# A change to a kernel

A Trainium2 kernel in raw Bass. Each change is traced through the code before it is run; then its result is given, and at the end why.

## The inputs

The reference program's inputs, by name, type and shape:

~~~text
x: float32 [8, 512, 320]
ctx_768: float32 [8, 64, 192]
L0_xattn_n1_g: float32 [320]
L0_xattn_n1_b: float32 [320]
L0_xattn_q1: float32 [320, 320]
L0_xattn_k1: float32 [320, 320]
L0_xattn_v1: float32 [320, 320]
L0_xattn_o1_w: float32 [320, 320]
L0_xattn_o1_b: float32 [320]
L0_xattn_n2_g: float32 [320]
L0_xattn_n2_b: float32 [320]
L0_xattn_q2: float32 [320, 320]
L0_xattn_k2: float32 [192, 320]
L0_xattn_v2: float32 [192, 320]
L0_xattn_o2_w: float32 [320, 320]
L0_xattn_o2_b: float32 [320]
L0_xattn_n3_g: float32 [320]
L0_xattn_n3_b: float32 [320]
L0_xattn_ff_w1: float32 [320, 2560]
L0_xattn_ff_b1: float32 [2560]
L0_xattn_ff_w2: float32 [1280, 320]
L0_xattn_ff_b2: float32 [320]
L1_xattn_ln1_g: float32 [320]
L1_xattn_ln1_b: float32 [320]
L1_xattn_ln2_g: float32 [320]
L1_xattn_ln2_b: float32 [320]
L1_xattn_ln3_g: float32 [320]
L1_xattn_ln3_b: float32 [320]
L1_xattn_Wq1: float32 [320, 320]
L1_xattn_Wk1: float32 [320, 320]
L1_xattn_Wv1: float32 [320, 320]
L1_xattn_Wo1: float32 [320, 320]
L1_xattn_bo1: float32 [320]
L1_xattn_Wq2: float32 [320, 320]
L1_xattn_Wk2: float32 [192, 320]
L1_xattn_Wv2: float32 [192, 320]
L1_xattn_Wo2: float32 [320, 320]
L1_xattn_bo2: float32 [320]
L1_xattn_Wff1: float32 [320, 2560]
L1_xattn_bff1: float32 [2560]
L1_xattn_Wff2: float32 [1280, 320]
L1_xattn_bff2: float32 [320]
~~~

## The kernel

This version passes the check below. Parts that the changes do not touch are left out, as marked.

~~~python
from contextlib import ExitStack
import numpy as np
import concourse.bass as bass
from concourse import mybir
ALU = mybir.AluOpType
ACT = mybir.ActivationFunctionType
AX = mybir.AxisListType
F32, F32R, BF16 = mybir.dt.float32, mybir.dt.float32r, mybir.dt.bfloat16
P = 128
BATCH, TOK, D = 8, 512, 320
CTX_TOK, CTX_D = 64, 192
HEADS, DH = 20, 16
FF = 1280
TT = TOK // P
QUADS = HEADS // 4
NQ = BATCH * QUADS
FEAT_TILES = (128, 128, 64)
FFC = FF // P
VCOL = 32
ZCOL = 384
SHIFT = 96
# ... lines 22 to 25 left out
class Signals:
    def __init__(self, nc, ctx):
        self.nc, self.ctx, self.sems, self.past = nc, ctx, {}, {}
        self.used, self.spare = 0, []
# ... lines 30 to 37 left out
    def retire(self, names):
        for name in names:
            self.spare.append((self.sems.pop(name), self.past.pop(name)))
    def before(self, name):
        self[name]
        return self.past[name]
    def passed(self, name, n):
        self[name]
        self.past[name] += n
# ... lines 47 to 59 left out
def words(t):
    return t.bitcast(F32)
def rows(ap, start, n):
    return ap[bass.ds(start, n), :]
# ... lines 64 to 69 left out
class Quad:
    def __init__(self, it, c, per_turn=4):
        self.it, self.c, self.per_turn = it, c, per_turn
# ... lines 73 to 84 left out
def setup(nc, s, k):
    with nc.Block() as block:
        @block.gpsimd
        def _(pool):
# ... lines 89 to 100 left out
            for ab in range(2):
                last = SHIFT + 3 * ab + 2
# ... lines 103 to 126 left out
class Split:
    def __init__(self, nc, s, ctx, name, dram, over=None, by_row=False):
        self.dram, (self.K, self.N), self.by_row = dram, dram.shape, by_row
        self.full, self.rest = self.K // P, self.K % P
        assert self.rest in (0, 64)
        if over:
            assert self.full == over.full and self.N == over.N and self.rest <= over.rest
            self.hi, self.lo = over.hi, over.lo
            if self.rest:
                self.tail = over.tail
            return
        self.hi = ctx.enter_context(nc.sbuf_tensor(s.fresh(name + "_hi"), [P, self.full, self.N], F32R))
        self.lo = ctx.enter_context(nc.sbuf_tensor(s.fresh(name + "_lo"), [P, self.full, self.N], F32R))
        if self.rest:
            self.tail = ctx.enter_context(nc.sbuf_tensor(s.fresh(name + "_tail"), [P, self.N], F32R))
# ... lines 142 to 151 left out
class PoolLoader:
    CH = 3
    def __init__(self, nc, s, ctx, weights, W=320):
        self.s, self.W, self.jobs = s, W, weight_jobs(weights, self.CH, W)
        self.stage = ctx.enter_context(nc.sbuf_tensor(s.fresh("stage"), [P, 2, self.CH, self.W], F32))
        self.tail_hi = ctx.enter_context(nc.sbuf_tensor(s.fresh("tail_hi"), [P, 2, self.W], F32R))
        self.loaded = [f"pool_w_loaded{slot}" for slot in range(2)]
        self.counts = [s.before(x) for x in self.loaded]
        self.hi0, self.split0, self.tail0 = (s.before(x) for x in ("pool_hi_done", "pool_split", "pool_tail_lo"))
        self.tails = 0
    def start(self, pool, j):
# ... lines 163 to 175 left out
        if w.rest:
            for half in range(2):
                last = w.dram[w.full * P:w.K, n0:n0 + nn]
                pool.dma_start(st[64 * half:64 * half + 64, nch, 0:nn], by_row(last) if w.by_row else last
                               ).then_inc(loaded, 16)
                self.counts[j % 2] += 16
    def split(self, pool, j, count):
# ... lines 183 to 189 left out
        if w.rest:
            pool.tensor_tensor(w.tail[:, cols], st[:, nch, 0:nn], self.tail_hi[:, j % 2, 0:nn].bitcast(F32),
                               ALU.subtract).then_inc(self.s["pool_tail_lo"], 1)
# ... lines 193 to 195 left out
        pool.tensor_tensor(w.lo[:, c0:c0 + nch, cols], st[:, 0:nch, 0:nn], w.hi[:, c0:c0 + nch, cols].bitcast(F32),
                           ALU.subtract).then_inc(self.s["pool_split"], 1)
    def turn(self, pool, i):
# ... lines 199 to 201 left out
        if 1 <= i <= len(self.jobs):
            self.split(pool, i - 1, count)
    def passed(self):
        for name, count in zip(self.loaded, self.counts):
            self.s.passed(name, count - self.s.before(name))
# ... lines 207 to 212 stand in the diff
        self.tile = ctx.enter_context(nc.sbuf_tensor(s.fresh("early_bias"), [P, D], F32))
        self.loaded, self.added, self.n = s.before("bias_loaded"), s.before("bias_added"), 0
    def load(self, pool):
        pool.dma_start(self.tile[:, :], self.vec.rearrange("(o c) -> o c", o=1).broadcast_to([P, D])
                       ).then_inc(self.s["bias_loaded"], 16)
# ... lines 218 to 224 left out
    def passed(self):
        self.s.passed("bias_loaded", 16)
        self.s.passed("bias_added", self.n)
def product(pe, out, w, cols, act_hi, act_lo, tok, weight_moves):
# ... lines 229 to 234 left out
    for n, (wt, at) in enumerate(terms):
# ... lines 236 to 238 left out
class Opening:
    def __init__(self, nc, s, k, own, weights, weights1, K2, V2, K21, V21):
        def sb(name, shape, dt=F32):
            return own.enter_context(nc.sbuf_tensor(s.fresh(name), shape, dt))
        self.s, self.k = s, k
        self.weights, self.stores = [*weights, *weights1], (K2, V2, K21, V21)
        self.stage = [sb("ctx_stage", [P, w.full + 1, w.N]) for w in self.weights]
        self.tail_hi = sb("ctx_tail_hi", [P, len(self.weights), D], F32R)
        self.k_hi, self.k_lo = sb("k_hi", [P, 3, TOK], F32R), sb("k_lo", [P, 3, TOK], F32R)
        self.vpad = sb("ctx_vpad", [P, TT, HEADS, VCOL])
        self.k1, self.v1 = sb("k1", [P, 3, TOK]), sb("v1", [P, TT, D])
        self.nat = self.v1[:, :, 0:2 * P]
        self.hi, self.lo = sb("ctxT_hi", [P, 2, TOK], F32R), sb("ctxT_lo", [P, 2, TOK], F32R)
        self.n_loads = [3 if w.rest else 1 for w in self.weights]
        self.counts = {"x_first": 16, "x_loaded": 16 * (BATCH - 1), "c_loaded": 32, "c_w_hi": 4, "c_w_lo": 4,
                       "c_turned": 2, "c_hi": 2, "c_lo": 2, "c_prod": 14, "c_khi": 3, "c_out": 7, "c_out1": 7,
                       "c_vset": 2, "c_absmax": 1, "c_stored": 16 * 9, "c_v_stored": 16 * 9,
                       **{f"c_w_loaded{j}": 16 * n for j, n in enumerate(self.n_loads)}}
        self.at = {x: s.before(x) for x in self.counts}
    def take_banks(self, bank):
        self.bank = bank
    def wait(self, eng, name, count):
        eng.wait_ge(self.s[name], self.at[name] + count)
# ... lines 262 to 271 left out
    def load_weight(self, eng, j):
        w, st, loaded = self.weights[j], self.stage[j], self.s[f"c_w_loaded{j}"]
        eng.dma_start(st[:, 0:w.full, :], w.dram[0:w.full * P, :].rearrange("(c p) n -> p c n", p=P)).then_inc(loaded, 16)
        if w.rest:
            for half in range(2):
                eng.dma_start(st[64 * half:64 * half + 64, w.full, :], w.dram[w.full * P:w.K, :]).then_inc(loaded, 16)
    def store_keys(self, sp):
        s, (K2, V2, K21, V21) = self.s, self.stores
        for m, M in enumerate(FEAT_TILES):
            self.wait(sp, "c_out", m + 1)
            for K2part, t in zip(K2, (self.k_hi, self.k_lo)):
                dst = K2part.rearrange("(b f) t -> f b t", b=BATCH)[m * P:m * P + M]
                sp.dma_start(dst, words(t[0:M, m, :]).rearrange("p (b t) -> p b t", b=BATCH)).then_inc(s["c_stored"], 16)
# ... lines 285 to 287 left out
    def set_values(self, pool):
        s = self.s
        pool.memset(self.vpad[:, :, :, DH:VCOL], 0.0).then_inc(s["c_vset"], 1)
        self.wait(pool, "c_vset", 1)
        pool.memset(self.vpad[:, :, :, DH:DH + 1], 1.0).then_inc(s["c_vset"], 1)
    def store_values(self, pool):
        s, (K2, V2, K21, V21) = self.s, self.stores
        self.wait(pool, "c_vset", 2)
        for t in range(TT):
            self.wait(pool, "c_out", 3 + t + 1)
            for half in range(2):
                dst = V2.rearrange("(b h k) c -> b k h c", b=BATCH, h=HEADS)[2 * t + half]
                pool.dma_start(dst, self.vpad[64 * half:64 * half + 64, t, :, :]).then_inc(s["c_v_stored"], 16)
# ... lines 301 to 365 left out
    def vector_ahead(self, dve):
        for c in range(2):
            self.wait(dve, "c_hi", c + 1)
            dve.tensor_tensor(self.lo[:, c, :], self.bank[c][:, :], self.hi[:, c, :].bitcast(F32), ALU.subtract
                              ).then_inc(self.s["c_lo"], 1)
        self.second_part(dve, 1)
    def vector(self, dve, split):
        s, k = self.s, self.k
        dve.memset(k.ctx_amax[:, :, :], 0.0).then_inc(s["c_absmax"], 1)
        for m, M in enumerate(FEAT_TILES):
            self.wait(dve, "c_khi", m + 1)
            dve.tensor_tensor(self.k_lo[0:M, m, :], self.bank_of(m)[0:M, :], self.k_hi[0:M, m, :].bitcast(F32),
                              ALU.subtract).then_inc(s["c_out"], 1)
        self.wait(dve, "c_vset", 2)
        for t in range(TT):
            self.wait(dve, "c_prod", 3 + t + 1)
            dve.tensor_copy(self.vpad[:, t, :, 0:DH], self.bank_of(3 + t)[:, 0:D].rearrange("p (h c) -> p h c", c=DH)
                            ).then_inc(s["c_out"], 1)
        split(0)
        self.second_part(dve, 2)
        self.second_part(dve, 3)
        split(1)
        split(2)
        self.wait(dve, "c_absmax", 1)
        for m, M in enumerate(FEAT_TILES):
# ... lines 391 to 395 left out
    def passed(self):
        for name, n in self.counts.items():
            self.s.passed(name, n)
        for name in ("pool_w_loaded0", "pool_w_loaded1", "bias_loaded", "last_shares_stored"):
            self.s.before(name)
        self.s.retire([name for name in self.counts if name not in ("c_loaded", "c_v_stored")
# ... lines 402 to 408 stand in the diff
        has_o = wo is not None
        scale = [("scale", m) for m in range(3)] if recips is not None else []
        oT, oproj, zT = ([(x, m) for m in range(n)] for x, n in (("oT", 3), ("oproj", TT), ("zT", 3)))
        items = [] if main == "ff" else [(x, m) for x in main for m in range(TT if x == "v" else 3)]
# ... lines 413 to 433 left out
        if main == "ff":
            turns = ([] if by_feature else oT) + oproj + zT
            turned = {st: ("misc", n, len(turns)) for n, st in enumerate(turns)}
# ... lines 437 to 463 left out
        if has_o:
            attn = sb("attn_T", [P, 3, TOK]) if by_feature else sb("attn_nat", [P, TT, ZCOL])
            n_attn = 3 if by_feature else TT + 1
            if scale:
                n_attn, shares = 5, sb("shares", [2 * HEADS, TOK], F32R)
# ... lines 469 to 482 left out
        def two_banks(name):
            return [ctx.enter_context(nc.psum_tensor(s.fresh(f"{name}{i}"), [P, TOK], F32)) for i in range(2)]
# ... lines 485 to 489 left out
        at = {x: s.before(x) for x in (
            "d_const", "attn_in_loaded", "spread_set", "oT_split", "oT_hi_done", "bias2_added", "bn_done",
            "aggr_done", "stats_ready", "rstd_ready", "z_most", "z_ready", "hT_hi_done",
            "g_full", "a_full", "gelu_done", "ff_used", "ff_hi_done", "ff_split", "ffT_used", "y_drained",
            "out_full", "out_hi_done", "out_drained", "amax_done", "v_set", "amax_set", "final_stored", "next_bias_loaded", "w_hi_done", "w_lo_done", "w_loaded0",
            "w_loaded1", "w_loaded2")}
        for g in groups:
            at[g + "_full"], at[g + "_drained"] = s.before(g + "_full"), s.before(g + "_drained")
# ... lines 498 to 525 left out
        def loop(eng, step, between=None):
# ... lines 527 to 543 left out
        with nc.Block() as block:
            @block.sync
            def _(sp):
                def load_attn_T(b, split_b=None):
# ... lines 548 to 562 left out
                    for half in range(2):
                        sp.dma_start(attn[64 * half:64 * half + 64, 2, :], src[2 * P:D]).then_inc(s["attn_in_loaded"], 16)
                def load_attn(b, turned_b=None):
# ... lines 566 to 575 left out
                    last = rows(attn_in, b * (QUADS * TOK) + (QUADS - 1) * TOK, TOK).rearrange(
                        "(t p) c -> p t c", t=TT)
                    sp.dma_start(attn[:, :, D:ZCOL], last).then_inc(s["attn_in_loaded"], 16)
                def store_sample(b):
# ... lines 580 to 596 left out
                    if final is not None:
                        sp.wait_ge(s["y_drained"], at["y_drained"] + b * TT + 2 * TT)
                        dst = rows(final, b * TOK, TOK).rearrange("(t p) c -> p t c", p=P)
# ... lines 600 to 602 left out
                def load_w(j):
# ... lines 604 to 606 left out
                    for half in range(2):
                        sp.dma_start(w_stage[j][64 * half:64 * half + 64, w.full, :], w.dram[w.full * P:w.K, :]
                                     ).then_inc(s[f"w_loaded{j}"], 16)
                if opening:
                    opening.load_x(sp, 0)
                    opening.load_weight(sp, 0)
                    load_w(0)
                elif load:
# ... lines 615 to 619 left out
                for tile, vec in ((g_col, ln_g), (b_col, ln_b)):
                    sp.dma_start(tile[:, 0:2], vec[0:2 * P].rearrange("(c p) -> p c", p=P),
                                 allow_slow_non_contiguous=True).then_inc(s["d_const"], 16)
                    for half in range(2):
                        sp.dma_start(tile[64 * half:64 * half + 64, 2:3],
# ... lines 625 to 629 left out
                                 ).then_inc(s["d_const"], 16)
                if opening:
                    load_w(1)
                    load_w(2)
# ... lines 634 to 644 stand in the diff
                    store_sample(b)
                for b in range(BATCH - early, BATCH):
                    store_sample(b)
                for slot in range(SR if n_qk else 0):
# ... lines 649 to 653 left out
                if opening:
                    for name in ("c_stored", "c_v_stored"):
                        opening.wait(sp, name, opening.counts[name])
# ... lines 657 to 659 left out
            def _(pool):
                def set_v(pool):
                    pool.memset(vpad[:, :, :, DH:VCOL], 0.0).then_inc(s["v_set"], 1)
                    pool.wait_ge(s["v_set"], at["v_set"] + 1)
                    pool.memset(vpad[:, :, :, DH:DH + 1], 1.0).then_inc(s["v_set"], 1)
                def between(pool):
                    opening.load_weight(pool, 2)
                    opening.load_weight(pool, 3)
                    opening.store_values(pool)
                if opening:
                    opening.load_ctx(pool)
                    set_v(pool)
                    opening.set_values(pool)
                    opening.load_weight(pool, 1)
                elif n_v:
                    set_v(pool)
                def step(st, b, r):
                    if st[0] == "stats":
# ... lines 678 to 683 stand in the diff
                            loader.passed()
                    elif st[0] == "norm" and next_bias is not None:
                        wait_alone(pool, s, "z_ready", at["z_ready"] + b + 1)
                        x = k.x[:, bass.ds(b * TT, TT), :]
                        pool.tensor_tensor(x, x, next_tile[:, :].unsqueeze(1).broadcast_to([P, TT, D]), ALU.add)
                    elif st[0] == "norm" and main == "ff":
                        if isinstance(b, int) and b == 0:
# ... lines 691 to 697 left out
                if loader is None or main == "ff":
                    loop(pool, step, between if opening else None)
                else:
# ... lines 701 to 706 left out
                    loader.passed()
# ... lines 708 to 859 left out
            def _(dve):
                def second_part(j):
# ... lines 862 to 865 left out
                    dve.tensor_tensor(w.lo[:, :, :], w_stage[j][:, 0:w.full, :], w.hi[:, :, :].bitcast(F32),
                                      ALU.subtract).then_inc(s["w_lo_done"], 1)
# ... lines 868 to 874 left out
                if opening:
                    opening.wait(dve, "x_first", 16)
# ... lines 877 to 879 left out
                def step(st, b, r):
# ... lines 881 to 888 left out
                    elif kind == "oT":
# ... lines 890 to 892 left out
                        dve.tensor_tensor(oT_lo[:, m, :], src, oT_hi[:, m, :].bitcast(F32), ALU.subtract
# ... lines 894 to 898 left out
                    elif kind == "stats":
# ... lines 900 to 908 left out
                        if opening and isinstance(b, int) and b == 0:
                            opening.second_part(dve, 0)
                    elif kind == "norm":
                        dve.wait_ge(s["rstd_ready"], at["rstd_ready"] + b + 1)
                        for t in range(TT):
                            ins = dve.tensor_scalar(z[:, t, 0:D], xt(b, t), mv[:, t, 0:1], rstd[:, t:t + 1],
                                                    ALU.subtract, ALU.mult)
                            if not act_doubles:
# ... lines 917 to 922 stand in the diff
                            for j in range(3):
                                second_part(j)
                    elif kind == "zT":
                        dve.wait_ge(s["hT_hi_done"], at["hT_hi_done"] + b * 3 + m + 1)
                        dve.tensor_tensor(hT_lo[:, r % HR, m, :], h32[:, (r * 3 + m) % HB, :], hT_hi[:, r % HR, m, :].bitcast(F32), ALU.subtract
                                          ).then_inc(s[turned[st][0] + "_drained"], 1)
                    elif kind == "ff1":
# ... lines 930 to 934 left out
                        dve.tensor_tensor(ff_lo[:, m % 2, :], ff32[:, m % 2, :], ff_hi[:, m % 2, :].bitcast(F32),
                                          ALU.subtract).then_inc(s["ff_split"], 1)
# ... lines 937 to 941 left out
                    elif kind in ("q", "k"):
                        n = items.index(st)
                        M, bank, slot = FEAT_TILES[m], item_bank(n, r), n % SR
                        if layer == 0:
                            dve.wait_ge(s["out_hi_done"], at["out_hi_done"] + b * n_qk + n + 1)
                            slot_free(dve, "lo_stored", n, b)
                            dve.tensor_tensor(st_lo[0:M, slot, :], bank[0:M, :], st_hi[0:M, slot, :].bitcast(F32),
                                              ALU.subtract).then_inc(s["out_drained"], 1)
# ... lines 950 to 954 left out
                    elif kind == "v":
                        n = items.index(st)
                        bank, pad = item_bank(n, r), vpad[:, m, :, 0:DH]
# ... lines 958 to 968 left out
                def between(dve):
                    opening.vector(dve, second_part)
                    opening.wait(dve, "x_loaded", opening.counts["x_loaded"])
# ... lines 972 to 992 left out
def self_attention(nc, s, k, q, kk, v, out, recips, next_weights, bias):
# ... lines 994 to 996 left out
    HALF_ROWS = 64
    SHIFT_ROW = 3 * DH
    ROWS = SHIFT_ROW + 3
    with ExitStack() as ctx:
        def sb(name, shape, dt=F32):
            return ctx.enter_context(nc.sbuf_tensor(s.fresh(name), shape, dt))
# ... lines 1003 to 1011 left out
        sums, shares = (k.m_all[0:TT * HEADS, P * i:P * i + P] for i in range(2))
        share_hi, share_lo = (k.s_all[0:TT * HEADS, P * i:P * i + P].bitcast(F32R) for i in range(2))
# ... lines 1014 to 1018 left out
        at = {x: s.before(x) for x in (
            "a_first_set", "a_rows_set", "a_parts_set", "a_nat_full", "a_nat_free", "a_part_chain", "a_parts_ready",
            "a_turn_full", "a_turn_free", "a_pv_done", "a_o_copied", "a_recip", "a_sums_loaded", "a_recip_stored", "a_share_split",
            *(f"a_qk_loaded{u}" for u in range(RING)),
            *(f"a_{x}{r}" for x in ("shift_loaded", "v_loaded", "o_stored") for r in range(2)))}
        def wait(eng, name, count):
            if count > 0:
                eng.wait_ge(s[name], at[name] + count)
# ... lines 1027 to 1042 left out
        def load_rows(eng, n, stack, drams, which, halves):
            u = n % RING
            for slot, part in enumerate(which):
                src = rows(drams[part], n * 64, 64).rearrange("(pr ab r) t -> ab r pr t", pr=2, ab=2)
                for ab in halves:
# ... lines 1048 to 1064 stand in the diff
                    load_rows(sp, n, stack, drams, which, halves)
                def load_shift(n):
                    wait(sp, "a_turn_free", shift_use(n) + 1)
                    for pr in range(2):
                        for ab in range(2):
                            h, first = 2 * pr + ab, HALF_ROWS * ab + SHIFT_ROW
                            sp.dma_start(words(q_stack[first:first + 3, n % RING, pr, :]),
                                         words(shift_sb[3 * h:3 * h + 3, n % 2, :])
                                         ).then_inc(s[f"a_shift_loaded{n % 2}"], 16)
                load(0, q_stack, q, (0, 0, 1))
                wait(sp, "a_first_set", 2)
                load(0, k_stack, kk, (0, 1, 0), (1,))
                load(1, q_stack, q, (0, 0, 1))
                wait(sp, "a_rows_set", 2)
                load(1, k_stack, kk, (0, 1, 0))
                for n in range(-2, NQ + 2):
                    if exists(n + AHEAD):
                        if exists(n - 1):
                            wait(sp, "a_turn_free", use_of(n - 1, UNITS - 1) + 1)
                        load(n + AHEAD, q_stack, q, (0, 0, 1))
                    if exists(n + 1):
                        load_shift(n + 1)
                    if exists(n + AHEAD):
                        load(n + AHEAD, k_stack, kk, (0, 1, 0))
                    if exists(n - 2):
                        wait(sp, "a_o_copied", n - 1)
                        sp.dma_start(rows(out, (n - 2) * P, P), o_sb[:, n % 2, :]).then_inc(s[f"a_o_stored{n % 2}"], 16)
                    if exists(n - 3) and (n - 3) % QUADS == QUADS - 1:
                        load_sums(sp, (n - 3) // QUADS)
                    if exists(n - 6) and (n - 6) % QUADS == QUADS - 1:
                        store_shares(sp, (n - 6) // QUADS, "a_recip_stored")
# ... lines 1096 to 1101 left out
            def _(pe):
                def natural(n, tiles):
                    for t in tiles:
                        pr, qt, ab = t // 8, t % 8 // 2, t % 2
                        half = slice(HALF_ROWS * ab, HALF_ROWS * ab + SHIFT_ROW)
# ... lines 1107 to 1110 left out
                def transposed(n, j):
                    pr, kt, use = j // TT, j % TT, use_of(n, j)
                    wait(pe, "a_turn_free", use - 1)
                    for ab in range(2):
                        half = slice(HALF_ROWS * ab, HALF_ROWS * ab + ROWS)
# ... lines 1116 to 1153 left out
            def _(act):
                wait(act, "a_first_set", 2)
                load_rows(act, 0, k_stack, kk, (0, 1, 0), (0,))
                for n in range(-2, NQ + 2):
                    if exists(n - 2):
                        wait(act, "a_pv_done", n - 1)
                        wait(act, f"a_o_stored{n % 2}", 16 * (n // 2 - 1))
                        act.copy(o_sb[:, n % 2, :], o_ps[:, :]).then_inc(s["a_o_copied"], 1)
                    for j in range(UNITS):
                        if exists(n):
# ... lines 1164 to 1166 left out
                                wait(act, "a_pv_done", n - 1)
                            act.activation(probs[:, n % 2, 2 * pr:2 * pr + 2, kt, :], sT[use % 2][:, :, :], ACT.Exp,
                                           scale=DH ** -0.5).then_inc(s["a_turn_free"], 1)
                        if exists(n + 1) and j == 1:
# ... lines 1171 to 1178 stand in the diff
                    ins.then_inc(s["a_part_chain"], 1)
                    wait(pool, "a_part_chain", count)
                pool.memset(words(k_stack[64:P, 0, :, :]), 1.0).then_inc(s["a_first_set"], 1)
                pool.memset(words(k_stack[64:P, 1:, :, :]), 1.0).then_inc(s["a_rows_set"], 1)
# ... lines 1183 to 1195 stand in the diff
                    mine = neg_max[:, n % 2, :, :]
                    one, two, three = (parts[:, :, i:12:3] for i in range(3))
                    chained(pool.tensor_copy(one, mine), 3 * n + 1)
                    chained(pool.tensor_tensor(rest[:, :, :], mine, one, ALU.subtract), 3 * n + 2)
                    chained(pool.tensor_copy(two, rest[:, :, :]), 3 * n + 3)
# ... lines 1201 to 1225 stand in the diff
                            wait(dve, "a_parts_ready", n + 1)
                        wait(dve, "a_nat_full", 16 * (n + 2) + t + 1)
                        dve.tensor_reduce(neg_max[:, n % 2, qt, 2 * pr + ab:2 * pr + ab + 1],
# ... lines 1229 to 1247 stand in the diff
    HALF_ROWS = 64
    SHIFT_ROW = 3 * DH
    ROWS = SHIFT_ROW + 3
    TILES = 4 * TT
# ... lines 1252 to 1262 left out
    with ExitStack() as ctx:
# ... lines 1264 to 1271 left out
        counts = {
# ... lines 1273 to 1277 left out
            "e_sum_min": 1, "a_recip": 1, "e_recip_turned": 1, "e_recip_max": 1, "e_recip_spread": 1, "e_w_step": 1,
# ... lines 1279 to 1289 left out
        at = {name: s.before(name) for name in counts}
        def wait(eng, name, count):
            eng.wait_ge(s[name], at[name] + count)
        def load_part(eng, turn, stack, drams, loaded, groups=slice(0, PER)):
# ... lines 1294 to 1310 left out
        with ExitStack() as own:
# ... lines 1312 to 1330 left out
            with nc.Block() as block:
# ... lines 1332 to 1389 left out
                def _(pe):
# ... lines 1391 to 1397 left out
                    for n in range(NQ):
# ... lines 1399 to 1405 left out
                        for t in range(TILES):
                            i = n * TILES + t
                            pr, qt, ab = t // 8, t % 8 // 2, t % 2
                            half = slice(HALF_ROWS * ab, HALF_ROWS * ab + SHIFT_ROW)
# ... lines 1410 to 1415 left out
                def _(dve):
# ... lines 1417 to 1427 left out
                    dve.reciprocal(k.inv_step[:, :], k.step[:, :]).then_inc(s["e_inv_step"], 1)
# ... lines 1429 to 1521 left out
        with ExitStack() as own:
# ... lines 1523 to 1547 left out
            with nc.Block() as block:
                @block.sync
                def _(sp):
# ... lines 1551 to 1565 left out
                    for n in range(NQ + 2):
# ... lines 1567 to 1574 left out
                        if n >= 2:
                            wait(sp, "a_o_scaled", n - 1)
                            for h in range(4):
                                sp.dma_start(rows(out, (n - 2) * 64 + h * DH, DH), o_sb[(n - 2) % 4][VCOL * h:VCOL * h + DH, :]
                                             ).then_inc(s[f"a_o_stored{(n - 2) % 4}"], 16)
                    for r in range(4):
                        wait(sp, f"a_o_stored{r}", 64 * (NQ // 4))
                @block.tensor
                def _(pe):
                    def unit(u):
# ... lines 1585 to 1594 left out
                        for ab in range(2):
                            half = slice(HALF_ROWS * ab, HALF_ROWS * ab + ROWS)
# ... lines 1597 to 1613 left out
                    wait(pe, "a_recip", 1)
# ... lines 1615 to 1649 left out
                def _(dve):
                    def scale_output(n):
                        wait(dve, "a_pv_done", TT * (n + 1))
                        if n >= 4:
                            wait(dve, f"a_o_stored{n % 4}", 64 * (n // 4))
# ... lines 1655 to 1658 left out
                    dve.reciprocal(k.red[:, 1:2], k.red[:, 0:1]).then_inc(s["a_recip"], 1)
# ... lines 1660 to 1688 left out
        s.retire([name for name in counts if name.startswith(("a_", "e_"))])
def cross_attention(nc, s, k, q, kk, v, out, next_weights, bias):
    PER, LOOK, RING, KEYS = QUADS, 3, 8, 3
    QROWS = SHIFT
    ROWS = QROWS + 6
    N_Q, N_K, N_V = 3, 6, 2
    with ExitStack() as ctx:
        def sb(name, shape, dt=F32):
            return ctx.enter_context(nc.sbuf_tensor(s.fresh(name), shape, dt))
        def psum(name, shape):
            return ctx.enter_context(nc.psum_tensor(s.fresh(name), shape, F32))
# ... lines 1700 to 1735 left out
        at = {name: s.before(name) for name in counts}
        def wait(eng, name, count):
            if count > 0:
                eng.wait_ge(s[name], at[name] + count)
# ... lines 1740 to 1749 left out
        with nc.Block() as block:
# ... lines 1751 to 1880 left out
            def _(pool):
# ... lines 1882 to 1884 left out
                pool.memset(words(k_stack[:, 0]), 0.0).then_inc(s["x_first_cleared"], 1)
# ... lines 1886 to 1889 left out
                for n in range(NQ):
# ... lines 1891 to 1897 left out
                    pool.tensor_tensor(three, rest[:, :, :], two, ALU.subtract).then_inc(s["x_parts_ready"], 1)
# ... lines 1899 to 1903 left out
            def _(dve):
                def norm(n):
# ... lines 1906 to 1909 left out
                    dve.reciprocal(recip[:, r], o[:, :, :, DH]).then_inc(s["x_recip"], 1)
# ... lines 1911 to 1918 left out
                dve.memset(words(parts[:, :, :]), 0.0).then_inc(s["x_parts_set"], 1)
                wait(dve, "x_first_cleared", 1)
                select(slice(0, 1), "x_first_selected")
                dve.memset(words(k_stack[:, 1:]), 0.0).then_inc(s["x_cleared"], 1)
# ... lines 1923 to 1941 left out
def exact_cross_attention(nc, s, k, q, kk, v, out, next_weights):
# ... lines 1943 to 1949 left out
    ROWS = 3 * VH
# ... lines 1951 to 1958 left out
    with ExitStack() as ctx:
# ... lines 1960 to 1980 left out
        at = {name: s.before(name) for name in counts}
        def wait(eng, name, count):
            if count > 0:
                eng.wait_ge(s[name], at[name] + count)
        with ExitStack() as own:
# ... lines 1986 to 1995 left out
            with nc.Block() as block:
                @block.sync
                def _(sp):
# ... lines 1999 to 2008 left out
                    for half in range(2):
                        sp.dma_start(k_raw[64 * half:64 * half + 64, 2, :], kk[2 * P:D]).then_inc(s["y_k_loaded"], 16)
# ... lines 2011 to 2013 left out
                def _(pe):
                    def scores(bank, u, start):
                        tile, half = tile_of(u), half_of(u)
# ... lines 2017 to 2050 left out
                def _(dve):
# ... lines 2052 to 2083 left out
                    dve.reciprocal(k.inv_step[:, :], k.step[:, :]).then_inc(s["y_inv_step"], 1)
# ... lines 2085 to 2089 left out
                    dve.reciprocal(k.neg_inv_c, k.neg_c).then_inc(s["y_scal"], 1)
# ... lines 2091 to 2129 left out
                def _(pool):
# ... lines 2131 to 2134 left out
                    pool.affine_select(out=mask[:, :], in_=mask[:, :], compare_op=ALU.is_ge, fill=0.0, base=0,
                                       pattern=[[-DH, VH]], channel_multiplier=1).then_inc(s["y_masks"], 1)
                    wait(pool, "y_masks", 2)
                    pool.affine_select(out=mask[:, :], in_=mask[:, :], compare_op=ALU.is_ge, fill=0.0, base=DH - 1,
                                       pattern=[[DH, VH]], channel_multiplier=-1).then_inc(s["y_masks"], 1)
# ... lines 2140 to 2162 left out
        with ExitStack() as own:
# ... lines 2164 to 2175 left out
            with nc.Block() as block:
# ... lines 2177 to 2192 left out
                def _(pe):
                    def scores(u):
                        tile, half = tile_of(u), half_of(u)
# ... lines 2196 to 2208 left out
                    def products(u):
                        tile, half = tile_of(u), half_of(u)
# ... lines 2211 to 2268 left out
                def _(dve):
# ... lines 2270 to 2277 left out
                    dve.reciprocal(k.red[:, 1:2], k.red[:, 0:1]).then_inc(s["y_recip"], 1)
# ... lines 2279 to 2294 left out
                    for i in range(3):
# ... lines 2296 to 2299 left out
                        if i < 2:
                            wait(dve, "y_part", 3 * i + 3)
                            for m in range(3):
                                part, left = sides(m, i)
                                dve.tensor_tensor(left, left, part, ALU.subtract).then_inc(s["y_rest"], 1)
# ... lines 2305 to 2317 left out
def transformer(nc, inputs, out):
    with ExitStack() as ctx:
        s = Signals(nc, ctx)
        def sb(name, shape, dt=F32):
            return ctx.enter_context(nc.sbuf_tensor(name, shape, dt))
        def scratch(name, shape, dt=F32):
            return nc.dram_tensor(name, shape, dt).ap()
        class Kept:
# ... lines 2326 to 2337 left out
        F = BATCH * D
        self_out, self_shares = scratch("self_out", (NQ * P, TOK)), scratch("self_shares", (2 * BATCH * HEADS, TOK))
        self_out_T = scratch("self_out_T", (BATCH * D, TOK))
        cross_out = scratch("cross_out", (NQ * TOK, 4 * DH))
        cross_out_T = scratch("cross_out_T", (BATCH * D, TOK))
        w = {n[len("L0_xattn_"):]: a for n, a in inputs.items() if n.startswith("L0_xattn_")}
        q0, k0, q20 = ([scratch(f"{x}_{part}", (F, TOK)) for part in ("hi", "lo")] for x in ("q0", "k0", "q20"))
        v0 = scratch("v0", (NQ * TOK, 4 * VCOL))
        k20 = [scratch(f"k20_{part}", (F, CTX_TOK)) for part in ("hi", "lo")]
        v20 = scratch("v20", (NQ * 4 * CTX_TOK, VCOL))
        k21, v21 = scratch("k21", (D, TOK)), scratch("v21", (TOK, D))
        with ExitStack() as own:
            ws = [Split(nc, s, own, x, w[x]) for x in ("q1", "k1", "v1")]
            wk, wv = (Split(nc, s, own, x, w[x]) for x in ("k2", "v2"))
            wk1, wv1 = (Split(nc, s, own, x, inputs["L1_xattn_" + x]) for x in ("Wk2", "Wv2"))
            opening = Opening(nc, s, k, own, [wk, wv], [wk1, wv1], k20, v20, k21, v21)
            dense_phase(nc, s, k, 0, "qkv", w["n1_g"], w["n1_b"], ws, stores={"q": q0, "k": k0, "v": v0}, load=True,
# ... lines 2355 to 2365 stand in the diff
            cross_attention(nc, s, k, q20, k20, v20, cross_out, [wo2, *w2], w["o2_b"])
            dense_phase(nc, s, k, 0, "ff", w["n3_g"], w["n3_b"], [w1, *w2], wo2, cross_out,
                        ff_bias=(w["ff_b1"], w["ff_b2"]))
        w = {n[len("L1_xattn_"):]: a for n, a in inputs.items() if n.startswith("L1_xattn_")}
        q1, k1, q21 = (scratch(x, (F, TOK)) for x in ("q1", "k1", "q21"))
        v1 = scratch("v1", (NQ * TOK, 4 * VCOL))
        q1w = [scratch(f"q1_part{part}", (F, TOK), BF16) for part in range(3)]
        k1w, shift1 = scratch("k1w", (F, TOK), BF16), scratch("shift1", (4 * NQ, 3, TOK), BF16)
        v1w = scratch("v1w", (NQ * TOK, 4 * VCOL), BF16)
        with ExitStack() as own:
            ws = [Split(nc, s, own, x, w[x]) for x in ("Wq1", "Wk1", "Wv1")]
            dense_phase(nc, s, k, 1, "qkv", w["ln1_g"], w["ln1_b"], ws, stores={"q": [q1], "k": [k1], "v": v1}, load=True)
        with ExitStack() as own:
            wq, wo, w1 = (Split(nc, s, own, x, w[x]) for x in ("Wq2", "Wo1", "Wff1"))
            exact_self_attention(nc, s, k, q1, k1, v1, q1w, k1w, v1w, shift1, self_out_T, [wq, wo, w1],
                                 w["bo1"])
            dense_phase(nc, s, k, 1, "q", w["ln2_g"], w["ln2_b"], [wq], wo, self_out_T, stores={"q": [q21]},
                        by_feature=True, next_bias=w["bo2"])
            wo2 = Split(nc, s, own, "Wo2", w["Wo2"], over=wq)
            w2 = [Split(nc, s, own, "Wff2", rows(w["Wff2"], 0, 2 * P), over=wo)]
            exact_cross_attention(nc, s, k, q21, k21, v21, cross_out_T, [wo2, *w2])
            w2.append(Split(nc, s, own, "Wff2", rows(w["Wff2"], 2 * P, FF - 2 * P)))
# ... lines 2388 to 2403 left out
~~~

## The check

Each version is built for the chip and then run in the instruction-level simulator with its race detector on. The run must end, and the outputs must be finite and agree with the reference within bounds. A version can fail by a data race, a semaphore race, a deadlock, NaN or inf, wrong values, a read of memory that it has not written, or a refusal by the build. The simulator fills memory that was never written with NaN and refuses most reads of bytes that still belong to an earlier tile. The race detector takes semaphore waits and drains, with what follows from them, as order. Queue order serves between TensorE's matmuls and transposes, except in the row-tile case below; on another engine it does not order a compute instruction's write after an earlier compute instruction's read, whatever the distance. It also counts as data races, when nothing orders them, two engines on one PSUM bank and 32-partition quadrant, reads included; two matmuls from different row tiles of one tiling mode into one bank and quadrant; and two Pool instructions in which different Q7 cores both read or both write the same 16 partitions, the cores being counted from each operand's start partition. A wait on an engine's compute instruction covers its earlier compute instructions. Most reads of SBUF or PSUM bytes last written under another tensor's name are refused, padding included.

## Change 1, to the kernel above

~~~diff
--- before.py
+++ after.py
@@ -207,6 +207,20 @@
         self.s.passed("pool_hi_done", len(self.jobs))
         self.s.passed("pool_split", len(self.jobs))
         self.s.passed("pool_tail_lo", self.tails)
+class LastShares:
+    def __init__(self, s, load_sums, invert, split):
+        self.s, self.load_sums, self.invert_sums, self.split_shares = s, load_sums, invert, split
+        self.stored = s.before("last_shares_stored")
+    def load(self, sp):
+        self.load_sums(sp, BATCH - 1)
+    def invert(self, dve):
+        self.invert_sums(dve, BATCH - 1)
+    def split_and_store(self, pool):
+        self.split_shares(pool, BATCH - 1, "last_shares_stored")
+    def wait_stored(self, sp):
+        sp.wait_ge(self.s["last_shares_stored"], self.stored + 32)
+    def passed(self):
+        self.s.passed("last_shares_stored", 32)
 class EarlyBias:
     def __init__(self, nc, s, ctx, k, vec):
         self.s, self.k, self.vec = s, k, vec
@@ -402,7 +416,7 @@
                        and not name.startswith("c_w_loaded")])
 def dense_phase(nc, s, k, layer, main, ln_g, ln_b, ws, wo=None, attn_in=None,
                 ff_bias=None, stores=None, final=None, next_weights=(), by_feature=False, next_bias=None, load=False,
-                opening=None, recips=None, recips_stored=None):
+                opening=None, recips=None, last_shares=None):
     with ExitStack() as ctx:
         def sb(name, shape, dt=F32):
             return ctx.enter_context(nc.sbuf_tensor(s.fresh(name), shape, dt))
@@ -634,11 +648,13 @@
                     for b in range(1, BATCH):
                         opening.load_x(sp, b)
                     opening.store_keys(sp)
+                if last_shares:
+                    last_shares.load(sp)
                 early = 3 if has_o and main == "q" else 2
                 for b in range(1, early if has_o else 0):
                     load_attn(b, b - 1)
-                if recips_stored:
-                    sp.wait_ge(s[recips_stored], s.before(recips_stored))
+                if last_shares:
+                    last_shares.wait_stored(sp)
                 with sp.Fori(0, BATCH - early) as b:
                     if has_o:
                         load_attn(b + early, b + (early - 1))
@@ -678,6 +694,8 @@
                         pool.wait_ge(s["stats_ready"], at["stats_ready"] + b + 1)
                         pool.tensor_tensor(rstd[:, :], var_eps[:, :], k.neghalf[:, :], ALU.pow
                                            ).then_inc(s["rstd_ready"], 1)
+                        if last_shares and isinstance(b, int) and b == 0:
+                            last_shares.split_and_store(pool)
                         if main == "ff" and loader and isinstance(b, int) and b == 0:
                             for i in range(len(loader.jobs) + 1):
                                 loader.turn(pool, i)
@@ -917,6 +935,8 @@
                                 ins = dve.tensor_scalar(z[:, t, D:ZCOL], xt(b, t)[:, 2 * P:D], mv[:, t, 0:1],
                                                         rstd[:, t:t + 1], ALU.subtract, ALU.mult)
                         ins.then_inc(s["z_most" if act_doubles else "z_ready"], 1)
+                        if last_shares and isinstance(b, int) and b == 0:
+                            last_shares.invert(dve)
                         if opening and isinstance(b, int) and b == 0:
                             opening.vector_ahead(dve)
                         elif load and isinstance(b, int) and b == 0:
@@ -1048,17 +1068,29 @@
                     first = HALF_ROWS * ab + DH * slot
                     eng.dma_start(words(stack[first:first + DH, u, :, :]), src[ab]
                                   ).then_inc(s[f"a_qk_loaded{u}"], 16)
+        def load_sums(sp, b):
+            for r in range(2):
+                wait(sp, f"a_o_stored{r}", 16 * ((QUADS * (b + 1) - r + 1) // 2))
+            sums_of = rows(out, b * (QUADS * P), QUADS * P).rearrange("(h c) t -> h c t", c=VCOL)[:, DH, :]
+            sp.dma_start(sums, sums_of.rearrange("h (x t) -> h x t", t=P)).then_inc(s["a_sums_loaded"], 16)
+        def invert(dve, b):
+            wait(dve, "a_sums_loaded", 16 * (b + 1))
+            wait(dve, "a_share_split", 2 * b)
+            dve.reciprocal(shares, sums).then_inc(s["a_recip"], 1)
+        def split_shares(pool, b, stored=None):
+            wait(pool, "a_recip", b + 1)
+            wait(pool, "a_recip_stored", 32 * b)
+            pool.tensor_copy(share_hi, shares).then_inc(s["a_share_split"], 1)
+            wait(pool, "a_share_split", 2 * b + 1)
+            pool.tensor_tensor(share_lo, shares, share_hi.bitcast(F32), ALU.subtract).then_inc(s["a_share_split"], 1)
+            if stored:
+                store_shares(pool, b, stored)
+        def store_shares(eng, b, stored):
+            wait(eng, "a_share_split", 2 * b + 2)
+            for i, half in enumerate((share_hi, share_lo)):
+                eng.dma_start(rows(recips, (2 * b + i) * HEADS, HEADS).rearrange("h (x t) -> h x t", t=P), words(half)
+                              ).then_inc(s[stored], 16)
         with nc.Block() as block:
-            def load_sums(eng, b):
-                for r in range(2):
-                    wait(eng, f"a_o_stored{r}", 16 * ((QUADS * (b + 1) - r + 1) // 2))
-                sums_of = rows(out, b * (QUADS * P), QUADS * P).rearrange("(h c) t -> h c t", c=VCOL)[:, DH, :]
-                eng.dma_start(sums, sums_of.rearrange("h (x t) -> h x t", t=P)).then_inc(s["a_sums_loaded"], 16)
-            def store_shares(eng, b, stored):
-                wait(eng, "a_share_split", 2 * b + 2)
-                for i, half in enumerate((share_hi, share_lo)):
-                    eng.dma_start(rows(recips, (2 * b + i) * HEADS, HEADS).rearrange("h (x t) -> h x t", t=P), words(half)
-                                  ).then_inc(s[stored], 16)
             @block.sync
             def _(sp):
                 def load(n, stack, drams, which, halves=(0, 1)):
@@ -1171,8 +1203,6 @@
                             wait(act, "a_turn_full", shift_use(n + 1) + 1)
                             wait(act, f"a_shift_loaded{(n + 1) % 2}", 64 * ((n + 1) // 2))
                             act.copy(shift_sb[:, (n + 1) % 2, :], shift_bank(n + 1)).then_inc(s["a_turn_free"], 1)
-                wait(act, "a_recip", BATCH - 1)
-                load_sums(act, BATCH - 1)
             @block.gpsimd
             def _(pool):
                 def chained(ins, count):
@@ -1183,13 +1213,6 @@
                 wait(pool, "a_parts_set", 1)
                 wait(pool, "a_rows_set", 2)
                 early.load(pool)
-                def split_shares(b):
-                    wait(pool, "a_recip", b + 1)
-                    wait(pool, "a_recip_stored", 32 * b)
-                    pool.tensor_copy(share_hi, shares).then_inc(s["a_share_split"], 1)
-                    wait(pool, "a_share_split", 2 * b + 1)
-                    pool.tensor_tensor(share_lo, shares, share_hi.bitcast(F32), ALU.subtract
-                                       ).then_inc(s["a_share_split"], 1)
                 for n in range(NQ):
                     wait(pool, "a_nat_free", 16 * (n + 1))
                     wait(pool, "a_turn_full", shift_use(n - 1) + 1 if n else 0)
@@ -1201,25 +1224,19 @@
                     pool.tensor_tensor(three, rest[:, :, :], two, ALU.subtract).then_inc(s["a_parts_ready"], 1)
                     wait(pool, "a_parts_ready", n + 1)
                     if n > 2 * QUADS and n % QUADS == 1:
-                        split_shares(n // QUADS - 2)
+                        split_shares(pool, n // QUADS - 2)
                     loader.turn(pool, n)
                     if n < BATCH * TT:
                         early.add(pool, n)
-                for b in (BATCH - 2, BATCH - 1):
-                    split_shares(b)
-                store_shares(pool, BATCH - 1, "last_shares_stored")
+                split_shares(pool, BATCH - 2)
             @block.vector
             def _(dve):
                 dve.memset(words(k_stack[0:64, 0, :, :]), 1.0).then_inc(s["a_first_set"], 1)
                 dve.memset(words(parts[:, :, :]), 0.0).then_inc(s["a_parts_set"], 1)
                 dve.memset(words(k_stack[0:64, 1:, :, :]), 1.0).then_inc(s["a_rows_set"], 1)
-                def invert(b):
-                    wait(dve, "a_sums_loaded", 16 * (b + 1))
-                    wait(dve, "a_share_split", 2 * b)
-                    dve.reciprocal(shares, sums).then_inc(s["a_recip"], 1)
-                for n in range(-2, NQ + 4):
+                for n in range(-2, NQ + 1):
                     if not exists(n + 2) and exists(n - 4) and (n - 4) % QUADS == QUADS - 1:
-                        invert((n - 4) // QUADS)
+                        invert(dve, (n - 4) // QUADS)
                     for t in range(16 if exists(n + 2) else 0):
                         pr, qt, ab = t // 8, t % 8 // 2, t % 2
                         if t == 0:
@@ -1229,19 +1246,21 @@
                                           nat[(16 * (n + 2) + t) % 3][:, :], AX.X, ALU.max, negate=True
                                           ).then_inc(s["a_nat_free"], 1)
                         if t == 8 and exists(n - 4) and (n - 4) % QUADS == QUADS - 1:
-                            invert((n - 4) // QUADS)
+                            invert(dve, (n - 4) // QUADS)
         for name, n in {
                 "a_first_set": 2, "a_rows_set": 2, "a_parts_set": 1, "a_nat_full": 16 * NQ, "a_nat_free": 16 * NQ,
                 "a_part_chain": 3 * NQ, "a_parts_ready": NQ, "a_turn_full": len(uses), "a_turn_free": len(uses),
                 "a_pv_done": NQ, "a_o_copied": NQ, "a_recip": BATCH,
-                "a_sums_loaded": 16 * BATCH, "a_recip_stored": 32 * (BATCH - 1), "last_shares_stored": 32, "a_share_split": 2 * BATCH,
+                "a_sums_loaded": 16 * BATCH, "a_recip_stored": 32 * (BATCH - 1), "a_share_split": 2 * BATCH,
                 **{f"a_qk_loaded{u}": 16 * N_QK * NQ // RING for u in range(RING)},
                 **{f"a_shift_loaded{r}": 64 * NQ // 2 for r in range(2)},
                 **{f"a_{x}{r}": 16 * NQ // 2 for x in ("v_loaded", "o_stored") for r in range(2)}}.items():
             s.passed(name, n)
-        s.retire(at)
+        s.retire([name for name in at if name not in ("a_o_stored0", "a_o_stored1", "a_sums_loaded", "a_recip",
+                                                      "a_recip_stored", "a_share_split")])
         loader.passed()
         early.passed()
+        return LastShares(s, load_sums, invert, split_shares)
 def exact_self_attention(nc, s, k, q, kk, v, qw, kw, vw, shift_dram, out, next_weights, bias):
     PER = QUADS
     W = TOK * D // P
@@ -2355,11 +2374,13 @@
                         opening=opening)
         with ExitStack() as own:
             wq, wo = (Split(nc, s, own, x, w[x], by_row=x == "o1_w") for x in ("q2", "o1_w"))
-            self_attention(nc, s, k, q0, k0, v0, self_out, self_shares, [wq, wo], w["o1_b"])
+            last = self_attention(nc, s, k, q0, k0, v0, self_out, self_shares, [wq, wo], w["o1_b"])
             w1 = Split(nc, s, own, "w1", w["ff_w1"])
             dense_phase(nc, s, k, 0, "q", w["n2_g"], w["n2_b"], [wq], wo, self_out, stores={"q": q20},
                         next_weights=[w1], by_feature=True, recips=self_shares,
-                        recips_stored="last_shares_stored")
+                        last_shares=last)
+            last.passed()
+            s.retire(["a_o_stored0", "a_o_stored1", "a_sums_loaded", "a_recip", "a_recip_stored", "a_share_split"])
             wo2 = Split(nc, s, own, "o2_w", w["o2_w"], over=wq)
             w2 = [Split(nc, s, own, "ff_w2", rows(w["ff_w2"], 0, 2 * P), over=wo),
                   Split(nc, s, own, "ff_w2", rows(w["ff_w2"], 2 * P, FF - 2 * P))]
~~~

### Trace

1. Hunks in order.
 - `LastShares`: wraps the sums load, inversion, split and store for batch 7; captures `s.before("last_shares_stored")`.
 - `dense_phase` signature: `recips_stored` becomes `last_shares`.
 - Dense SP: `last_shares.load(sp)` before the early `load_attn` calls; `wait_stored` before the `Fori`.
 - Dense Pool, "stats", b == 0: `split_and_store` after the `pow`. Dense DVE, "norm", b == 0: `invert`.
 - `self_attention`: `load_sums`, `invert`, `split_shares`, `store_shares` move above the Block.
 - ACT loses `wait(act, "a_recip", BATCH - 1)` and `load_sums(act, BATCH - 1)`. Pool splits only batch 6 at the end. DVE's range ends at NQ + 1.
 - Bookkeeping: six semaphores escape `retire`; `last_shares_stored` is passed later. `transformer` calls `last.passed()` and retires the six.

2. Waits after the move. `wait` adds to `at[name]`, a dictionary filled once at the start of `self_attention`. `s.passed("a_recip", BATCH)` changes `past`, not `at`, so `invert(dve, 7)` still waits for base + 128 on `a_sums_loaded` and base + 14 on `a_share_split`. The names stay in `sems` because the new list leaves them out of `retire`. They are retired after the dense phase with the full totals already in `past`: 128 sums, 8 recips, 16 splits, 224 stores, 320 per `a_o_stored`. `last_shares_stored` has its base taken before any increment, waits base + 32, and is passed 32. Totals close.

3. Sums for batch 7: does the DMA overwrite `sums` while `invert(6)` reads it? The deleted ACT wait was `a_recip` 7. The new issuer is SP. SP's loop reaches n = 40, where n - 6 = 34 and 34 % 5 == 4, so `store_shares(sp, 6)` runs and waits `a_share_split` 14. Pool made 13 and 14 after `wait(pool, "a_recip", 7)`. SP has therefore already waited past `invert(6)`, and its later `load_sums` is ordered.

4. Other batches on the short loops. DVE: `invert(0)` at n = 8, a middle one `invert(3)` at n = 23, `invert(6)` at n = 38 through the `not exists(n + 2)` branch (40 does not exist). The range now runs to 40, so n = 43 with `invert(7)` falls away. Pool: splits 0 to 5 at n = 11, 16, ..., 36, then 6. SP: `load_sums(6)` at n = 37 and none for 7, since n = 42 is outside its range. Each batch is handled once.

5. Batch 7's data chain. `load_sums(sp, 7)`: r = 0 gives (40 + 1)//2 = 20, r = 1 gives 40//2 = 20; both wait 320, the totals. All output stores have landed before `sums_of` is read, and the Trainium skill's DMA page says only the full increment shows landed data. `invert` waits 128 and split 14, so batch 6's reads of `shares` are done. Pool then waits `a_recip` 8 and `a_recip_stored` 224, so batch 6's store has finished reading `share_hi` and `share_lo`. The second split waits 15; the store waits 16. No gap in the chain.

6. Who reads the result? `load_attn` for samples 0 to 2 runs before `wait_stored` and needs only shares 0 to 2; `split_shares(6)` waited `a_recip_stored` 192 in the earlier block. Samples 3 to 7 follow `wait_stored`. Batch 6's store is covered too, because Pool waited 224 before issuing the last store. Every sample's shares are in DRAM first.

7. Can the dense phase lock up? SP issues the sums load without waiting on dense work. Pool increments `rstd_ready` before it blocks on `a_recip` 8. DVE's `norm` for sample 0 needs `rstd_ready` 1, raises its ready count, then inverts. Only afterwards does Pool store and SP enter the `Fori`. A cycle through SP would need DVE's norm(0) to follow work behind `wait_stored`, such as work on sample 3; three samples are loaded early, and the visible order gives no such need. The `loop` body and Pool's lines 701 to 706 are left out, including how b = 0 is peeled; the existing `isinstance(b, int) and b == 0` branches in the same steps show an integer first trip in other uses. No cycle appears in print.

8. Memory lifetime of the moved operands. `sums` and `shares` are columns 0:128 and 128:256 of `k.m_all`, 80 partitions; the split halves lie in `k.s_all`. Both belong to `k`, not to the closed `ctx`, so no other name takes their bytes. No printed dense line touches either. The writer of each is the same name as its reader.

9. What did ACT's deleted `load_sums` also cover? It held ACT in the block until all 40 stores from `o_sb` had landed; `o_sb` appears to be a tensor of this phase, whose bytes the next phase may reuse. The printed SP loop issues units 38 and 39 at n = 40 and 41, and its last printed output waits are for unit 34. Lines 1096 to 1101, directly after the printed part of that loop, are left out, so whether SP waits for those two stores there cannot be settled. The DRAM side is safe by step 5; the SBUF side remains the open risk.

10. Legality and neighbours. The reciprocal is SBUF to SBUF on DVE, starting at partition 0 on both sides. Pool's copy and subtract touch SBUF only, and their operands start at partition 0 like the 80 rows, so each Q7 core keeps its own 16 partitions beside the `pow`. No PSUM bank is added. Six semaphores live longer while at least fifteen others are still retired; the exact pool total cannot be formed.

11. Weighing. No certain fault was found. The riskiest new access is the SP load over `sums`, closed by `wait(eng, "a_share_split", 2 * b + 2)` in `store_shares(sp, 6)`. The residual doubts are the release of `o_sb` and the unseen peeling of sample 0. The forecast is a pass, with a data race on `o_sb` as the likeliest alternative.

Verdict before the run: it passes the check (chance of passing: 76 in 100).

### Result

The version passed the check. It also gave the right result on a Trainium2 chip.

## Why change 1 passed

A near version failed with a data race:

~~~text
RaceCondition: Single-core race (core 0)
READ(stage_192) without proper synchronization with prior op WRITE(stage_192) that updates pool_w_loaded0_145 to 80, but this READ only waited on pool_w_loaded0_145 >= 48. The prior op is SDMA packets on SWDGE queue 0 (qPoolDynamic) engines 0,1,2,3,4,5,6,7,8,9,10,11,12,13,14,15 (#31 on engine 0).
Prior Instruction I-9832 :  PL DMACopy out=[dt.float32@stage_192_set+640:[[1920, 64], [1, 320]]] in=[dt.float32@in_L0_xattn_ff_w1_set+655360:[[2560, 64], [1, 320]]] queue=qPoolDynamic mode=Copy oob_is_err=True cce_op=AluOpType.bypass single_packet=False ant_dge_precooked=False  update:S[pool_w_loaded0_145]+=16
[cut]
~~~

From that version to this one:

~~~diff
--- before.py
+++ after.py
@@ -1259,7 +1259,7 @@
         s.retire([name for name in at if name not in ("a_o_stored0", "a_o_stored1", "a_sums_loaded", "a_recip",
                                                       "a_recip_stored", "a_share_split")])
-        return LastShares(s, load_sums, invert, split_shares)
         loader.passed()
         early.passed()
+        return LastShares(s, load_sums, invert, split_shares)
 def exact_self_attention(nc, s, k, q, kk, v, qw, kw, vw, shift_dram, out, next_weights, bias):
     PER = QUADS
~~~

The new `return LastShares(s, load_sums, invert, split_shares)` ends a function whose last duties are `loader.passed()` and `early.passed()`. It must stand after both, and in this version it does.

`PoolLoader.__init__` takes `self.counts = [s.before(x) for x in self.loaded]`, so the dense phase's loader starts from whatever the previous loader recorded.

In the near version the return stands first and the two calls are dead code. `self_attention`'s weight on slot 0 has already raised the semaphore by 48 (one load and two tail halves, 16 each), but the recorded base stays at its old value, likely 0. The next loader then waits for 48 again, which the old increments already meet, while its own first job reaches 64, 80 and 96.

The message fits. The READ of `stage_192` "only waited on pool_w_loaded0_145 >= 48", and the prior WRITE, from `in_L0_xattn_ff_w1_set`, raises it to 80: the first tail half of `w1`'s first job (80 = 48 + 32). With `loader.passed()` reached, the base is 48 and the wait is 96.

The rule comes from the code (bases read from `past`) and the message. The Trainium skill's DMA page adds that only the full increment shows landed data.

The shares chain is ordered by the waits inside `load_sums`, `invert`, `split_shares` and `store_shares`, and by `wait_stored`.

The trace in hindsight. The steps that carried the forecast were 3 and 5; their counts hold on recount: splits to 14, then 320 per output store, 128 sums, `a_recip` 8, `a_recip_stored` 224. 

The gap is in step 2: "Totals close" covers the six kept semaphores and `last_shares_stored`, but the place of the return relative to `loader.passed()` and `early.passed()` was not tested. That is where the near version broke.

The pass settles, for the simulator, step 7's doubt about a cycle and step 9's doubt about `o_sb`; the chip run gave a right result. Steps 7 and 9 rested partly on left-out lines: the `loop` body, Pool's tail and the end of SP's block. Step 10 left the semaphore total unformed.

To carry over. When a change adds a return to a phase that records semaphore totals at its end, check that every such record (`loader.passed()`, `early.passed()`) is still reached. A missed one leaves the next phase's waits already met by old increments.
